# A change to a kernel

A Trainium2 kernel in raw Bass. Each change is traced through the code before it is run; then its result is given, and at the end why.

## The inputs

From the reference program:

~~~python
kernel_name = 'mk_seq_postln_d1_jaxref_r4_7253f3'
~~~

The reference program's inputs, by name, type and shape:

~~~text
L0_attn_x: float32 [8, 1024, 256]
L0_attn_Wq: float32 [256, 256]
L0_attn_bq: float32 [256]
L0_attn_Wk: float32 [256, 256]
L0_attn_bk: float32 [256]
L0_attn_Wv: float32 [256, 256]
L0_attn_bv: float32 [256]
L0_attn_Wo: float32 [256, 256]
L0_attn_bo: float32 [256]
L0_attn_ln_g: float32 [256]
L0_attn_ln_b: float32 [256]
L0_ffn_ln1_g: float32 [256]
L0_ffn_ln1_b: float32 [256]
L0_ffn_w1: float32 [1024, 256]
L0_ffn_b1: float32 [1024]
L0_ffn_ln2_g: float32 [1024]
L0_ffn_ln2_b: float32 [1024]
L0_ffn_w2: float32 [256, 1024]
L0_ffn_b2: float32 [256]
~~~

## The kernel

This version passes the check below. Parts that the changes do not touch are left out, as marked.

~~~python
from contextlib import ExitStack
import numpy as np
import concourse.bass as bass
from concourse import mybir
F32 = mybir.dt.float32
F32R = mybir.dt.float32r
ALU = mybir.AluOpType
ACT = mybir.ActivationFunctionType
AX_X = mybir.AxisListType.X
P = 128
EPS = 1e-5
ROUNDER = 1.5 * 2.0 ** 23
VEC = {}
# ... lines 14 to 16 left out
    VEC[_name] = (_at, _n)
# ... lines 18 to 20 left out
def wait_for(eng, semaphore, count):
    if not isinstance(count, int) or count > 0:
        eng.wait_ge(semaphore, count)
class Kept:
    def __init__(self, nc, ctx, C, F):
        def sb(name, shape, dt=F32):
            return ctx.enter_context(nc.sbuf_tensor(name, shape, dt))
        self.vecs = sb("vecs", [P, NVEC])
        self.rows = sb("rows", [P, len(ROW), C])
        self.ident = sb("ident", [P, P])
        self.ones = sb("ones", [P, P])
        T = F * (C // P) // C
        parts = [sb(name, [P, T * C], F32R) for name in ("x_hi_then_t1", "x_lo_then_t2")]
        self.xt_hi, self.xt_lo = (v[:].rearrange("p (t c) -> p t c", c=C) for v in parts)
        self.t1 = parts[0][:].rearrange("p (a f) -> p a f", f=F)
        self.t2 = parts[1][:].rearrange("p (m c) -> p m c", c=C)
        self.wstep = sb("wstep", [P, 2])
        self.bias1 = sb("bias1", [P, F // P])
        self.ff_u = sb("ff_u_row", [P, C])
        self.ff_c = sb("ff_c_row", [P, C])
def attention_phase(nc, kept, x_tok, x_chan, wq, wk, wv, wo, w1, w2, vecs_d, rows_d, ident_d, mask_d, x1_scratch):
    NB, _, T, C = x_tok.shape
    N = T * P
    CH = C // P
    D = 16
# ... lines 46 to 49 left out
    F = w1.shape[2]
    FC = F // P
    RW = C + P
    assert NB % 2 == 0 and CH == 2 and T == 8
    with ExitStack() as ctx:
        def sb(name, shape, dt=F32):
            return ctx.enter_context(nc.sbuf_tensor(name, shape, dt))
        def sem(name):
            return ctx.enter_context(nc.semaphore(name))
        ring = ctx.enter_context(nc.psum_tensor("ring", [P, 4, 512], F32))
# ... lines 60 to 75 left out
        vecs, rows, ident, ones = kept.vecs, kept.rows, kept.ident, kept.ones
# ... lines 77 to 85 left out
        u_row = sb("u_row", [P, C])
# ... lines 87 to 109 left out
        veZ = sb("veZ", [P, T])
# ... lines 111 to 113 left out
        rsZ = sb("rsZ", [P, T])
        nmr = sb("nmr", [P, T])
        nhalf = sb("nhalf", [P, T])
# ... lines 117 to 147 left out
        z_ok, z_mean, z_sq, z_var, z_eps, z_rstd, z_fin, x1_ok = (
            sem(s) for s in ("z_ok", "z_mean", "z_sq", "z_var", "z_eps", "z_rstd", "z_fin", "x1_ok"))
        q_tree = sem("q_tree")
        x1_out = sem("x1_out")
        def vec(name, c):
            return vecs[:, VEC[name][0] + c:VEC[name][0] + c + 1]
# ... lines 154 to 175 left out
        def _(sp):
# ... lines 177 to 187 left out
            def step(b, i, par, has_prev2, has_prev, has_k, has_next, has_next2):
                fixed = isinstance(b, int)
                pb2, nb, nb2 = (b + d if fixed else sp.snap(b + d) for d in (-2, 1, 2))
                if has_next2:
                    sp.wait_ge(xc_lo_ok, b + 2)
                    sp.dma_start(xc[:], x_chan[bass.ds(nb2, 1)].rearrange("o p c n -> (o p) c n")
                                 ).then_inc(xc_in, 16)
                if has_prev2:
                    store(pb2, b - 2)
                if not has_next2 and has_next:
                    sp.wait_ge(pt_tr, PAIRS * (NB - 1))
                    for n, w in enumerate((w1, w2)):
                        sp.dma_start(f_raw[n], w.rearrange("p a f -> p (a f)")).then_inc(f_in, 16)
                if has_next:
                    if has_prev:
                        sp.wait_ge(z_ok, T * b)
                    sp.dma_start(xt[:, 1 - par], x_tok[bass.ds(nb, 1)].rearrange("o p t c -> (o p) t c")
                                 ).then_inc(xt_in[1 - par], 16)
            def store(row, b):
                for g in range(NG):
                    sp.wait_ge(x1_ok, T * b + GROUP * (g + 1))
                    sp.dma_start(x1_scratch[bass.ds(row, 1), :, g * GROUP:(g + 1) * GROUP].rearrange(
                        "o p t c -> (o p) t c"), z[:, g * GROUP:(g + 1) * GROUP]).then_inc(x1_out, 16)
# ... lines 211 to 214 left out
        def _(pool):
# ... lines 216 to 243 left out
            def norm_rstd(b, g):
                gs = slice(g * GROUP, (g + 1) * GROUP)
                n = NG * b + g + 1
                pool.wait_ge(z_sq, T * b + GROUP * (g + 1))
                nc.gpsimd.tensor_tensor(vaZ[:, gs], zss[:, gs], inv_c[:, gs], ALU.mult).then_inc(z_var, 1)
                pool.wait_ge(z_var, n)
                nc.gpsimd.tensor_tensor(veZ[:, gs], vaZ[:, gs], eps[:, gs], ALU.add).then_inc(z_eps, 1)
                pool.wait_ge(z_eps, n)
                nc.gpsimd.tensor_tensor(rsZ[:, gs], veZ[:, gs], nhalf[:, gs], ALU.pow).then_inc(z_rstd, 1)
                pool.wait_ge(z_rstd, n)
                nc.gpsimd.tensor_tensor(nmr[:, gs], znm[:, gs], rsZ[:, gs], ALU.mult).then_inc(z_fin, 1)
                nc.gpsimd.tensor_tensor(vaZ[:, gs], vaZ[:, gs], rsZ[:, gs], ALU.mult).then_inc(z_fin, 1)
                pool.wait_ge(z_fin, 4 * n - 2)
                nc.gpsimd.tensor_tensor(vaZ[:, gs], vaZ[:, gs], rsZ[:, gs], ALU.mult).then_inc(z_fin, 1)
                pool.wait_ge(z_fin, 4 * n - 1)
                nc.gpsimd.tensor_tensor(z[:, gs, C], vaZ[:, gs], eps[:, gs], ALU.add).then_inc(z_fin, 1)
# ... lines 260 to 278 left out
            def step(b, i, par, has_prev2, has_prev, has_k, has_next, has_next2):
                if has_k:
                    tok_lo(b, par)
                    tok_c(b, par)
                if has_next:
                    q_denominator(b + 1, 1 - par, 0)
                if has_next2:
                    chan_lo(b + 2, par)
                if has_prev:
                    attention_rstd(b - 1, 0)
                if has_next:
                    q_denominator(b + 1, 1 - par, 1)
                if has_prev:
                    attention_rstd(b - 1, 1)
                if has_next:
                    q_normalise(b + 1, 1 - par, 0)
                    q_normalise(b + 1, 1 - par, 1)
                if has_prev:
                    norm_rstd(b - 1, 0)
                    norm_rstd(b - 1, 1)
            batches(pool, step)
        @block.scalar
        def _(act):
# ... lines 302 to 341 left out
            def normalise(b, g):
                act.wait_ge(z_fin, 4 * (NG * b + g + 1))
                for t in range(g * GROUP, (g + 1) * GROUP):
                    nc.scalar.activation(z[:, t, 0:C], z[:, t, 0:C], ACT.Identity, bias=nmr[:, t:t + 1],
                                         scale=rsZ[:, t:t + 1]).then_inc(x1_ok, 1)
# ... lines 347 to 356 left out
            def step(b, i, par, has_prev2, has_prev, has_k, has_next, has_next2):
# ... lines 358 to 409 left out
        def _(dve):
# ... lines 411 to 436 left out
            def q_centre(b, par, v):
                dve.wait_ge(q_mm, PAIRS * b + v + 1)
                src = q_bank(v).rearrange("p (h d) -> p h d", d=D)
# ... lines 440 to 448 left out
            def ternary_scales():
# ... lines 450 to 453 left out
                nc.vector.reciprocal(wscale[:], wmean[:]).then_inc(f_scale, 1)
                dve.wait_ge(f_scale, 1)
                nc.vector.reciprocal(kept.wstep[:], wscale[:]).then_inc(f_step, 1)
# ... lines 457 to 459 left out
            def ternary_top(n):
                dve.wait_ge(f_round, n + 1)
                nc.vector.tensor_scalar(f_raw[n], f_raw[n], ROUNDER, 1.0, ALU.subtract, ALU.min).then_inc(f_top, 1)
# ... lines 463 to 466 left out
            def folded_rows():
# ... lines 468 to 471 left out
                nc.vector.scalar_tensor_tensor(
                    out=kept.bias1[:], in0=bsum[:], scalar=kept.wstep[:, 0:1],
                    in1=vecs[:, VEC["b1"][0]:VEC["b1"][0] + FC], op0=ALU.mult, op1=ALU.add).then_inc(f_out, 1)
                dve.wait_ge(f_rows, 1)
                nc.vector.tensor_copy(kept.ff_u[:], qps[:, 0:C]).then_inc(f_out, 1)
                nc.vector.scalar_tensor_tensor(
                    out=kept.ff_c[:], in0=qps[:, C:2 * C], scalar=kept.wstep[:, 1:2], in1=rows[:, ROW["b2"]],
                    op0=ALU.mult, op1=ALU.add).then_inc(f_out, 1)
            def k_maximum(b, c):
                dve.wait_ge(k_mm, CH * b + c + 1)
                nc.vector.tensor_reduce(kmx[:, c:c + 1], ring[:, 2 * c:2 * c + 2].rearrange(
                    "p a n -> p (a n)"), AX_X, ALU.max).then_inc(k_max, 1)
# ... lines 484 to 489 left out
            def state(b):
                dve.wait_ge(s_mm, b + 1)
                for c in range(CH):
                    nc.vector.scalar_tensor_tensor(
                        out=s_f[:, c], in0=sps[:, c * C + c * P:c * C + (c + 1) * P], scalar=einv[:, c:c + 1],
                        in1=rows[:, ROW["bv"], c * P:(c + 1) * P], op0=ALU.mult, op1=ALU.add).then_inc(s_norm, 1)
                dve.wait_ge(s_norm, CH * (b + 1))
                for c in range(CH):
                    s0, s1 = s_cols(c)
                    nc.vector.tensor_tensor(r_f[:, c, s0:s1], s_f[:, c], mask[:], ALU.mult).then_inc(s_mask, 1)
                dve.wait_ge(s_mask, CH * (b + 1))
                for c in range(CH):
                    s0, s1 = s_cols(c)
                    nc.vector.tensor_reduce(srow[:, c:c + 1], r_f[:, c, s0:s1], AX_X, ALU.add).then_inc(s_sum, 1)
                dve.wait_ge(s_sum, CH * (b + 1))
                nc.vector.tensor_scalar(nmean[:], srow[:], -1.0 / C, None, ALU.mult).then_inc(s_mean, 1)
# ... lines 506 to 509 left out
            def projected(b):
                dve.wait_ge(m_mm, b + 1)
                dve.wait_ge(s_mean, b + 1)
                for c in range(CH):
                    m0, m1 = m_cols(c)
                    nc.vector.scalar_tensor_tensor(
                        out=r_f[:, c, m0:m1], in0=u_row[:], scalar=nmean[:, c:c + 1],
                        in1=sps[:, c * C:(c + 1) * C], op0=ALU.mult, op1=ALU.add).then_inc(m_cent, 1)
                dve.wait_ge(r_hi_ok, b + 1)
                split_lo(r_lo[:], r_f[:], r_hi[:]).then_inc(r_lo_ok, 1)
            def out_variance(b, g):
# ... lines 521 to 527 left out
                nc.vector.tensor_scalar(veA[:, gs], mvA[:, gs, 1], EPS, None, ALU.add).then_inc(a_eps, 1)
            def residual(b, par, g):
                dve.wait_ge(a_rstd, NG * b + g + 1)
                dve.wait_ge(xt_c_ok, b + 1)
                dve.wait_ge(y_out, T * b + GROUP * (g + 1))
                for t in range(g * GROUP, (g + 1) * GROUP):
                    nc.vector.scalar_tensor_tensor(
                        out=z[:, t, 0:C], in0=z[:, t, 0:C], scalar=rsA[:, t:t + 1],
                        in1=xt[:, par, t], op0=ALU.mult, op1=ALU.add, accum_out=zsum[:, t:t + 1]).then_inc(z_ok, 1)
                gs = slice(g * GROUP, (g + 1) * GROUP)
                dve.wait_ge(z_ok, T * b + GROUP * (g + 1))
                nc.vector.tensor_scalar(znm[:, gs], zsum[:, gs], -1.0 / C, None, ALU.mult).then_inc(z_mean, 1)
# ... lines 540 to 544 left out
            def pt_low(b, n):
# ... lines 546 to 548 left out
                split_lo(pt_lo[:, c, seg], ring[:, n], pt_hi[:, c, seg]).then_inc(pt_lo_ok, 1)
# ... lines 550 to 569 left out
            for g in range(NG):
                dve.wait_ge(q_exp, g + 1)
                nc.vector.tensor_reduce(qsum[:, g], qw[:, 0, g * GROUP:(g + 1) * GROUP].rearrange(
                    "p t (h d) -> p (t h) d", d=D), AX_X, ALU.add).then_inc(q_sum, 1)
                q_inverse(0, g)
            def folded_rows_out():
                dve.wait_ge(rows_mm, 1)
                nc.vector.tensor_copy(u_row[:], sps[:, 0:C]).then_inc(rows_ok, 1)
                nc.vector.tensor_tensor(c_row[:], aps[:, 0, 0:C], rows[:, ROW["bo"]], ALU.add).then_inc(rows_ok, 1)
            def step(b, i, par, has_prev2, has_prev, has_k, has_next, has_next2):
# ... lines 580 to 621 left out
                if has_k:
                    et_low(b, 0)
                    dve.wait_ge(k_exp, CH * (b + 1))
                    nc.vector.reciprocal(einv[:], esum[:]).then_inc(e_inv, CH)
# ... lines 626 to 652 left out
        def _(pe):
# ... lines 654 to 665 left out
            def ternary_folds():
                pe.wait_ge(f_tern, 2)
                j = VEC["ln1_b"][0]
                for m in range(FC):
                    for c in range(CH):
                        last = nc.tensor.matmul(sps[:, 2 * m:2 * m + 2], kept.t1[:, c, m * P:(m + 1) * P],
                                                vparts[:, j + c], start=(m == 0 and c == 0), stop=(c == CH - 1),
                                                skip_group_check=True)
# ... lines 674 to 683 left out
            def q_product(b, par, v):
# ... lines 685 to 689 left out
                for h in range(2):
# ... lines 691 to 694 left out
                    for c in range(CH):
                        ts = slice(t * P, (t + 1) * P)
                        for k, (a, w) in enumerate(split3(xc_hi[:, par, c, ts], xc_lo[:, par, c, ts],
                                                          w_hi[:, 0, c], w_lo[:, 0, c])):
                            last = nc.tensor.matmul(out, a, w, start=False, stop=(c == CH - 1 and k == 2),
                                                    skip_group_check=True)
# ... lines 701 to 717 left out
            def state_product(b):
                pe.wait_ge(xe_lo_ok, b + 1)
                for d in range(CH):
                    for a in range(CH):
                        ds = slice(d * P, (d + 1) * P)
# ... lines 723 to 756 left out
            def state_sum(b, n):
# ... lines 758 to 760 left out
                for t in (2 * n, 2 * n + 1):
                    for a in range(CH):
                        as_ = slice(a * P, (a + 1) * P)
                        for k, (x, e) in enumerate(split3(xt_hi[:, t, as_], xt_lo[:, t, as_],
                                                          et_hi[:, t], et_lo[:, t])):
                            last = nc.tensor.matmul(
                                sps[:, a * C:(a + 1) * C], x, e, start=(t == 0 and a == 0 and k == 0),
                                stop=(t == T - 1 and k == 2), skip_group_check=True)
                if n == PAIRS - 1:
                    last.then_inc(xe_mm, 1)
            def q_transposes(b, par, g):
                for c in range(CH):
# ... lines 773 to 775 left out
                    for j in range(GROUP):
                        last = nc.tensor.transpose(ring[:, n, j * P:(j + 1) * P],
                                                   qw[:, par, g * GROUP + j, c * P:(c + 1) * P], ident[:])
                    last.then_inc(pt_tr, 1)
            def e_transposes(b, n):
                pe.wait_ge(pt_lo_ok, PAIRS * b + n + 1)
                for h in range(2):
                    for c in range(CH):
                        t = 2 * n + h
                        last = nc.tensor.transpose(ring[:, n, h * C + c * P:h * C + (c + 1) * P],
                                                   ek[:, c, t * P:(t + 1) * P], ident[:])
                last.then_inc(et_tr, 1)
            def step(b, i, par, has_prev2, has_prev, has_k, has_next, has_next2):
# ... lines 789 to 799 left out
                if isinstance(b, int) and b == 0:
# ... lines 801 to 817 left out
                        if h == 1 and has_k:
                            e_transposes(b, j)
                    if has_k:
                        q_transposes(b, par, h)
                if has_k:
                    state_sum(b, 0)
                    e_transposes(b, 2)
                    state_sum(b, 1)
                    e_transposes(b, 3)
                    state_sum(b, 2)
                    state_sum(b, 3)
            batches(pe, step)
            ternary_folds()
def feed_forward_phase(nc, kept, x1_scratch, out):
    NB, _, T, _ = x1_scratch.shape
    FC, C = kept.t2.shape[1:]
    CH = C // P
    F = FC * P
# ... lines 836 to 869 stand in the diff
        rsH = sb("rsH", [P, TB])
        gain = sb("gain", [P, TB])
# ... lines 872 to 1179 stand in the diff
    x1 = nc.dram_tensor("x1_scratch", (NB, P, T, C + 1), F32, kind="Internal").ap()
    with ExitStack() as ctx:
        kept = Kept(nc, ctx, C, a["w1"].shape[2])
        attention_phase(nc, kept, a["x_tok"], a["x_chan"], a["wq"], a["wk"], a["wv"], a["wo"], a["w1"], a["w2"],
                        a["vecs"], a["rows"], a["ident"], a["mask"], x1)
        feed_forward_phase(nc, kept, x1, out)
def kernel(**inputs):
    import concourse.bacc as _bacc
    from concourse.bass_utils import run_bass_kernel_spmd as _run
    g = {k: np.asarray(v) for k, v in inputs.items()}
    x = g["L0_attn_x"]
    B, N, C = x.shape
    T = N // P
    x_tok = x.reshape(B, P, T, C)
    def kxn(w):
        wt = w.T
        return np.ascontiguousarray(wt.reshape(wt.shape[0] // P, P, wt.shape[1]).transpose(1, 0, 2))
    def col(v):
        return v.reshape(-1, P).T
    vec_of = {"bk": "L0_attn_bk", "ln_g": "L0_attn_ln_g", "ln_b": "L0_attn_ln_b", "ln1_g": "L0_ffn_ln1_g",
              "ln1_b": "L0_ffn_ln1_b", "b1": "L0_ffn_b1", "ln2_g": "L0_ffn_ln2_g", "ln2_b": "L0_ffn_ln2_b"}
    row_of = {"bq": "L0_attn_bq", "bv": "L0_attn_bv", "bo": "L0_attn_bo", "b2": "L0_ffn_b2"}
    head = np.arange(P) // 16
    arrays = {
# ... lines 1204 to 1206 left out
        "wo": kxn(g["L0_attn_Wo"]), "w1": kxn(g["L0_ffn_w1"]), "w2": kxn(g["L0_ffn_w2"]),
        "vecs": np.concatenate([col(g[vec_of[n]]) for n in VEC], axis=1),
        "rows": np.broadcast_to(np.stack([g[row_of[n]] for n in ROW])[None], (P, len(ROW), C)),
        "ident": np.eye(P, dtype=np.float32),
# ... lines 1211 to 1220 left out
~~~

## The check

Each version is built for the chip and then run in the instruction-level simulator with its race detector on. The run must end, and the outputs must be finite and agree with the reference within bounds. A version can fail by a data race, a semaphore race, a deadlock, NaN or inf, wrong values, a read of memory that it has not written, or a refusal by the build. The simulator fills memory that was never written with NaN and refuses most reads of bytes that still belong to an earlier tile. The race detector takes semaphore waits and drains, with what follows from them, as order. Queue order serves between TensorE's matmuls and transposes, except in the row-tile case below; on another engine it does not order a compute instruction's write after an earlier compute instruction's read, whatever the distance. It also counts as data races, when nothing orders them, two engines on one PSUM bank and 32-partition quadrant, reads included; two matmuls from different row tiles of one tiling mode into one bank and quadrant; and two Pool instructions in which different Q7 cores both read or both write the same 16 partitions, the cores being counted from each operand's start partition. A wait on an engine's compute instruction covers its earlier compute instructions. Most reads of SBUF or PSUM bytes last written under another tensor's name are refused, padding included.

## Change 1, to the kernel above

~~~diff
--- before.py
+++ after.py
@@ -836,34 +836,38 @@
     TB = 4
     TOK = TB * P
     NK = NB * T // TB
+    RING = 3
     DEPTH = 4
-    LAG = 3
-    POOL_SQ = 3
-    assert NK % 2 == 0 and T == 2 * TB
+    LAG = 4
+    POOL_SQ = 4
+    XB = 4
+    assert T == 2 * TB and FC == 2 * LAG
     with ExitStack() as ctx:
         def sb(name, shape, dt=F32):
             return ctx.enter_context(nc.sbuf_tensor("ff_" + name, shape, dt))
         def sem(name):
             return ctx.enter_context(nc.semaphore("ff_" + name))
-        hps = ctx.enter_context(nc.psum_tensor("hps", [P, 2, TOK], F32))
-        tps = ctx.enter_context(nc.psum_tensor("tps", [P, 2, TOK], F32))
-        yps = ctx.enter_context(nc.psum_tensor("yps", [P, 2, TB, C], F32))
-        x1 = sb("x1", [P, 2, TB, C + 1])
+        hps = ctx.enter_context(nc.psum_tensor("hps", [P, RING, TOK], F32))
+        tps = ctx.enter_context(nc.psum_tensor("tps", [P, TOK], F32))
+        yps = ctx.enter_context(nc.psum_tensor("yps", [P, TB, 512], F32))
+        x1 = sb("x1", [P, XB, TB, C + 1])
         x1c = sb("x1c", [P, 2, TB, C])
         xn = sb("xn", [P, TB, C])
         ht_hi, ht_lo = sb("ht_hi", [P, 2, CH, TOK], F32R), sb("ht_lo", [P, 2, CH, TOK], F32R)
-        gel = sb("gel", [P, FC, TOK])
         sq = sb("sq", [P, FC, TOK])
         a_hi, a_lo = sb("a_hi", [P, DEPTH, TOK], F32R), sb("a_lo", [P, DEPTH, TOK], F32R)
-        acc = sb("acc", [P, 2, 2, TOK])
-        accp = sb("accp", [P, TOK])
+        accp, accd = sb("accp", [P, TOK]), sb("accd", [P, TOK])
         z = sb("z", [P, 2, TB, C])
         t1, t2, vecs, ident, wstep, bias1 = kept.t1, kept.t2, kept.vecs, kept.ident, kept.wstep, kept.bias1
         u_row, c_row = kept.ff_u, kept.ff_c
+        w2 = sb("w2", [P, FC, C + 2], F32R)
+        g_hi = sb("g_hi", [P, FC], F32R)
+        flat, g_safe, g_all, g_inv, rho, sig = (sb(n, [P, FC]) for n in
+                                                ("flat", "g_safe", "g_all", "g_inv", "rho", "sig"))
         rs1 = sb("rs1", [P, TB])
         bnZ, mvZ, veZ, rsZ = sb("bnZ", [P, TB, 6]), sb("mvZ", [P, TB, 2]), sb("veZ", [P, TB]), sb("rsZ", [P, TB])
         nmr = sb("nmr", [P, TB])
-        sums = sb("sums", [P, 2 * TB])
+        sums = sb("sums", [P, TB])
         nmu = sb("nmu", [P, TB])
         msq = sb("msq", [P, TB])
         var = sb("var", [P, TB])
@@ -872,308 +876,350 @@
         yc = sb("yc", [P, TB, C])
         nhalf = sb("nhalf", [P, TB])
         fence = sb("fence", [P, 1])
-        x1_in = [sem(f"x1_in{n}") for n in range(2)]
+        x1_in = [sem(f"x1_in{n}") for n in range(XB)]
         half_ok = sem("half_ok")
+        g_step, w2_ok, s_ok = sem("g_step"), sem("w2_ok"), sem("s_ok")
         n_rstd, n_ok = sem("n_rstd"), sem("n_ok")
         x1c_ok = sem("x1c_ok")
         ht_tr, ht_hi_ok, ht_lo_ok = (sem(s) for s in ("ht_tr", "ht_hi_ok", "ht_lo_ok"))
         h_mm, gelu_ok, hi_ok, lo_ok, sq_ok = (sem(s) for s in ("h_mm", "gelu_ok", "hi_ok", "lo_ok", "sq_ok"))
         y_mm = sem("y_mm")
-        sum_g, sum_p, sum_q = sem("sum_g"), sem("sum_p"), sem("sum_q")
+        sum_p, sum_d = sem("sum_p"), sem("sum_d")
         r_tr, r_sum, r_mean, r_sq, r_var, r_eps, r_rstd, r_gain = (
             sem(s) for s in ("r_tr", "r_sum", "r_mean", "r_sq", "r_var", "r_eps", "r_rstd", "r_gain"))
         yc_ok, z_ok, z_stat, z_var, z_eps, z_rstd, z_nmr, o_ok = (
             sem(s) for s in ("yc_ok", "z_ok", "z_stat", "z_var", "z_eps", "z_rstd", "z_nmr", "o_ok"))
         o_out = [sem(f"o_out{n}") for n in range(2)]
-        Q_ADDS = FC - POOL_SQ
         P_ADDS = POOL_SQ - 1
+        D_ADDS = FC - POOL_SQ
         def vec(name, c):
             return vecs[:, VEC[name][0] + c:VEC[name][0] + c + 1]
-        def blocks(eng, body):
-            for par in range(2):
-                body(par, 0, par, par == 0, False)
-            with eng.Fori(1, NK // 2 - 1) as i:
-                for par in range(2):
-                    body(2 * i + par, i, par, False, False)
-            for par in range(2):
-                body(NK - 2 + par, NK // 2 - 1, par, False, par == 1)
-        def before2(k):
-            return not isinstance(k, int) or k >= 2
+        def ring(k, m):
+            return hps[:, (FC * k + m) % RING]
         block = ctx.enter_context(nc.Block())
         @block.sync
         def _(sp):
-            sp.dma_start(x1[:, 0], x1_scratch[0, :, 0:TB]).then_inc(x1_in[0], 16)
-            def step(k, i, par, first, last):
-                if not last:
-                    if not first:
-                        sp.wait_ge(n_ok, TB * k)
-                        sp.wait_ge(x1c_ok, k)
-                    src = x1_scratch[bass.ds(i, 1), :, TB:T] if par == 0 else x1_scratch[bass.ds(i + 1, 1), :, 0:TB]
-                    sp.dma_start(x1[:, 1 - par], src.rearrange("o p t c -> (o p) t c")).then_inc(x1_in[1 - par], 16)
-                if before2(k):
-                    store(sp, k - 2, i - 1, par)
-            def store(sp, k, i, par):
-                dst = out.rearrange("b p t c -> (b p) t c")[bass.ds(i * P, P), par * TB:(par + 1) * TB]
+            def load(k):
+                sp.dma_start(x1[:, k % XB], x1_scratch[k // 2, :, (k % 2) * TB:(k % 2 + 1) * TB]
+                             ).then_inc(x1_in[k % XB], 16)
+            def store(k):
+                dst = out[k // 2, :, (k % 2) * TB:(k % 2 + 1) * TB]
                 sp.wait_ge(o_ok, TB * (k + 1))
-                sp.dma_start(dst, z[:, par]).then_inc(o_out[par], 16)
-            blocks(sp, step)
-            for par in range(2):
-                store(sp, NK - 2 + par, NK // 2 - 1, par)
+                sp.dma_start(dst, z[:, k % 2]).then_inc(o_out[k % 2], 16)
+            for k in range(XB):
+                load(k)
+            for k in range(NK):
+                if k + XB < NK:
+                    sp.wait_ge(n_ok, TB * (k + 1))
+                    sp.wait_ge(x1c_ok, k + 1)
+                    load(k + XB)
+                if k >= 2:
+                    store(k - 2)
+            store(NK - 2)
+            store(NK - 1)
             for par in range(2):
                 sp.wait_ge(o_out[par], 8 * NK)
         @block.gpsimd
         def _(pool):
             nc.gpsimd.memset(nhalf[:], -0.5).then_inc(half_ok, 1)
             pool.wait_ge(half_ok, 1)
-            def pow_half(o, v, ready, n, done):
-                pool.wait_ge(ready, n)
-                nc.gpsimd.tensor_tensor(o[:], v[:], nhalf[:], ALU.pow).then_inc(done, 1)
-            def keep_residual(k, par, n):
-                pool.wait_ge(x1_in[par], 16 * n)
-                if not (isinstance(k, int) and k < 2):
-                    pool.wait_ge(z_ok, TB * (k - 1))
-                nc.gpsimd.tensor_tensor(x1c[:, par], x1[:, par, :, 0:C],
+            def norm_rstd(k):
+                pool.wait_ge(x1_in[k % XB], 16 * (k // XB + 1))
+                wait_for(pool, n_ok, TB * k)
+                nc.gpsimd.tensor_tensor(rs1[:], x1[:, k % XB, :, C], nhalf[:], ALU.pow).then_inc(n_rstd, 1)
+            def hidden_rstd(k):
+                pool.wait_ge(r_eps, k + 1)
+                nc.gpsimd.tensor_tensor(rsH[:], var[:], nhalf[:], ALU.pow).then_inc(r_rstd, 1)
+            def out_rstd(k):
+                pool.wait_ge(z_eps, k + 1)
+                wait_for(pool, o_ok, TB * k)
+                nc.gpsimd.tensor_tensor(rsZ[:], veZ[:], nhalf[:], ALU.pow).then_inc(z_rstd, 1)
+            def keep_residual(k):
+                pool.wait_ge(x1_in[k % XB], 16 * (k // XB + 1))
+                wait_for(pool, z_ok, TB * (k - 1))
+                nc.gpsimd.tensor_tensor(x1c[:, k % 2], x1[:, k % XB, :, 0:C],
                                         c_row[:].rearrange("p (o c) -> p o c", o=1).to_broadcast([P, TB, C]),
                                         ALU.add).then_inc(x1c_ok, 1)
-            def norm_rstd(k, par, n):
-                pool.wait_ge(x1_in[par], 16 * n)
-                wait_for(pool, n_ok, TB * k)
-                nc.gpsimd.tensor_tensor(rs1[:], x1[:, par, :, C], nhalf[:], ALU.pow).then_inc(n_rstd, 1)
-            norm_rstd(0, 0, 1)
-            def step(k, i, par, first, last):
-                if not last:
-                    norm_rstd(k + 1, 1 - par, i + 1 + par)
-                for m in range(1, FC):
-                    pool.wait_ge(gelu_ok, FC * k + m + 1)
-                    if m > 1:
-                        pool.wait_ge(sum_g, (FC - 1) * k + m - 1)
-                    elif not (isinstance(k, int) and k < 2):
-                        pool.wait_ge(r_tr, k - 1)
-                    a = gel[:, 0] if m == 1 else acc[:, par, 0]
-                    nc.gpsimd.tensor_tensor(acc[:, par, 0], a, gel[:, m], ALU.add).then_inc(sum_g, 1)
-                    if 1 <= m < POOL_SQ:
-                        pool.wait_ge(sq_ok, FC * k + m + 1)
-                        if m > 1:
-                            pool.wait_ge(sum_p, P_ADDS * k + m - 1)
-                        elif not first:
-                            pool.wait_ge(sum_q, Q_ADDS * k)
-                        a = sq[:, 0] if m == 1 else accp[:]
-                        nc.gpsimd.tensor_tensor(accp[:], a, sq[:, m], ALU.add).then_inc(sum_p, 1)
-                    if m == 3 and not first:
-                        pow_half(rsH, var, r_eps, k, r_rstd)
-                    if m == 5:
-                        keep_residual(k, par, i + 1)
-                    if m == 7 and not first:
-                        wait_for(pool, o_ok, TB * (k - 1))
-                        pow_half(rsZ, veZ, z_eps, k, z_rstd)
-            blocks(pool, step)
-            pow_half(rsH, var, r_eps, NK, r_rstd)
-            pool.wait_ge(o_ok, TB * (NK - 1))
-            pow_half(rsZ, veZ, z_eps, NK, z_rstd)
+            def square_sum(k, m):
+                pool.wait_ge(sq_ok, FC * k + m + 1)
+                if m > 1:
+                    pool.wait_ge(sum_p, P_ADDS * k + m - 1)
+                else:
+                    wait_for(pool, sum_d, D_ADDS * k)
+                a = sq[:, 0] if m == 1 else accp[:]
+                nc.gpsimd.tensor_tensor(accp[:], a, sq[:, m], ALU.add).then_inc(sum_p, 1)
+            norm_rstd(0)
+            norm_rstd(1)
+            for k in range(NK):
+                square_sum(k, 1)
+                if k >= 2:
+                    out_rstd(k - 2)
+                square_sum(k, 2)
+                if k + 2 < NK:
+                    norm_rstd(k + 2)
+                square_sum(k, 3)
+                keep_residual(k)
+                if k >= 1:
+                    hidden_rstd(k - 1)
+            out_rstd(NK - 2)
+            hidden_rstd(NK - 1)
+            out_rstd(NK - 1)
         @block.scalar
         def _(act):
-            def ht_high(k, par):
-                for c in range(CH):
-                    act.wait_ge(ht_tr, CH * k + c + 1)
-                    nc.scalar.activation(ht_hi[:, par, c], tps[:, c], ACT.Copy, scale=vec("ln1_g", c)
-                                         ).then_inc(ht_hi_ok, 1)
-            def normalise_out(k, par, h):
-                act.wait_ge(z_nmr, k + 1)
-                for t in range(h * TB // 2, (h + 1) * TB // 2):
-                    nc.scalar.activation(z[:, par, t], z[:, par, t], ACT.Identity, bias=nmr[:, t:t + 1],
-                                         scale=rsZ[:, t:t + 1]).then_inc(o_ok, 1)
-            ht_high(0, 0)
-            def gelu(k, m, first):
+            def ht_high(k, c):
+                act.wait_ge(ht_tr, CH * k + c + 1)
+                nc.scalar.activation(ht_hi[:, k % 2, c], tps[:], ACT.Copy, scale=vec("ln1_g", c)
+                                     ).then_inc(ht_hi_ok, 1)
+            def gelu(k, m):
                 act.wait_ge(h_mm, FC * k + m + 1)
-                if not first:
-                    act.wait_ge(lo_ok, FC * (k - 1) + m + 1)
-                    act.wait_ge(sum_g, (FC - 1) * (k - 1) + max(m, 1))
-                nc.scalar.activation(gel[:, m], hps[:, m % 2], ACT.Gelu, bias=bias1[:, m:m + 1],
+                nc.scalar.activation(ring(k, m), ring(k, m), ACT.Gelu, bias=bias1[:, m:m + 1],
                                      scale=wstep[:, 0:1]).then_inc(gelu_ok, 1)
-            def high_and_square(k, m, first):
-                act.wait_ge(gelu_ok, FC * k + m + 1)
-                if m >= DEPTH or not first:
-                    act.wait_ge(y_mm, FC * k + m - DEPTH + 1)
-                nc.scalar.activation(a_hi[:, m % DEPTH], gel[:, m], ACT.Copy, scale=vec("ln2_g", m)
+            def high_and_square(k, m):
+                n = FC * k + m
+                act.wait_ge(gelu_ok, n + 1)
+                wait_for(act, y_mm, n - DEPTH + 1)
+                nc.scalar.activation(a_hi[:, m % DEPTH], ring(k, m), ACT.Copy, scale=rho[:, m:m + 1]
                                      ).then_inc(hi_ok, 1)
-                if not first:
-                    if m < POOL_SQ:
-                        act.wait_ge(sum_p, P_ADDS * (k - 1) + max(m, 1))
-                    else:
-                        act.wait_ge(sum_q, Q_ADDS * (k - 1) + max(m - POOL_SQ, 1))
-                nc.scalar.activation(sq[:, m], gel[:, m], ACT.Square).then_inc(sq_ok, 1)
-            def step(k, i, par, first, last):
+                if m < POOL_SQ:
+                    wait_for(act, sum_p, P_ADDS * (k - 1) + max(m, 1))
+                else:
+                    wait_for(act, sum_d, D_ADDS * (k - 1) + max(m - POOL_SQ, 1))
+                nc.scalar.activation(sq[:, m], ring(k, m), ACT.Square).then_inc(sq_ok, 1)
+            for m in range(FC):
+                act.wait_ge(g_step, 1)
+                nc.scalar.activation(w2[:, m, 0:C], t2[:, m].bitcast(F32), ACT.Copy,
+                                     scale=g_hi[:, m:m + 1].bitcast(F32)).then_inc(w2_ok, 1)
+            for c in range(CH):
+                ht_high(0, c)
+            act.wait_ge(g_step, 6)
+            for k in range(NK):
                 for m in range(FC):
-                    gelu(k, m, first)
+                    gelu(k, m)
                     if m > 0:
-                        high_and_square(k, m - 1, first)
-                    elif not first:
-                        high_and_square(k - 1, FC - 1, isinstance(k, int) and k == 1)
-                    if m in (3, 5) and before2(k):
-                        normalise_out(k - 2, par, (m - 3) // 2)
-                    if m == 4 and not last:
-                        ht_high(k + 1, 1 - par)
-            blocks(act, step)
-            high_and_square(NK - 1, FC - 1, False)
-            for par in range(2):
-                for h in range(2):
-                    normalise_out(NK - 2 + par, par, h)
+                        high_and_square(k, m - 1)
+                    elif k > 0:
+                        high_and_square(k - 1, FC - 1)
+                    if m in (2, 4) and k + 1 < NK:
+                        ht_high(k + 1, m // 2 - 1)
+            high_and_square(NK - 1, FC - 1)
         @block.vector
         def _(dve):
-            def norm_apply(k, par):
+            def split_gain():
+                g = vecs[:, VEC["ln2_g"][0]:VEC["ln2_g"][0] + FC]
+                nc.vector.tensor_copy(g_hi[:], g).then_inc(g_step, 1)
+                dve.wait_ge(g_step, 1)
+                nc.vector.tensor_scalar(flat[:], g_hi[:].bitcast(F32), 0.0, None, ALU.is_equal).then_inc(g_step, 1)
+                dve.wait_ge(g_step, 2)
+                nc.vector.tensor_tensor(g_safe[:], g_hi[:].bitcast(F32), flat[:], ALU.add).then_inc(g_step, 1)
+                nc.vector.tensor_tensor(g_all[:], g, flat[:], ALU.add).then_inc(g_step, 1)
+                dve.wait_ge(g_step, 4)
+                nc.vector.reciprocal(g_inv[:], g_safe[:]).then_inc(g_step, 1)
+                dve.wait_ge(g_step, 5)
+                nc.vector.tensor_tensor(rho[:], g_all[:], g_inv[:], ALU.mult).then_inc(g_step, 1)
+                dve.wait_ge(g_step, 6)
+                nc.vector.reciprocal(flat[:], rho[:]).then_inc(g_step, 1)
+                dve.wait_ge(g_step, 7)
+                nc.vector.tensor_scalar(sig[:], flat[:], -1.0 / F, None, ALU.mult).then_inc(g_step, 1)
+                dve.wait_ge(g_step, 8)
+                nc.vector.tensor_copy(w2[:, :, C], sig[:]).then_inc(s_ok, 1)
+                dve.wait_ge(s_ok, 1)
+                nc.vector.tensor_tensor(w2[:, :, C + 1], sig[:], w2[:, :, C].bitcast(F32), ALU.subtract
+                                        ).then_inc(s_ok, 1)
+            def norm_apply(k):
                 dve.wait_ge(n_rstd, k + 1)
-                if not (isinstance(k, int) and k == 0):
-                    dve.wait_ge(ht_tr, CH * k)
+                wait_for(dve, ht_tr, CH * k)
                 for t in range(TB):
-                    nc.vector.tensor_scalar(xn[:, t], x1[:, par, t, 0:C], rs1[:, t:t + 1], None, ALU.mult
+                    nc.vector.tensor_scalar(xn[:, t], x1[:, k % XB, t, 0:C], rs1[:, t:t + 1], None, ALU.mult
                                             ).then_inc(n_ok, 1)
-            def ht_low(k, par):
-                for c in range(CH):
-                    dve.wait_ge(ht_hi_ok, CH * k + c + 1)
+            def ht_low(k, c):
+                dve.wait_ge(ht_hi_ok, CH * k + c + 1)
+                nc.vector.scalar_tensor_tensor(
+                    out=ht_lo[:, k % 2, c], in0=tps[:], scalar=vec("ln1_g", c),
+                    in1=ht_hi[:, k % 2, c].bitcast(F32), op0=ALU.mult, op1=ALU.subtract).then_inc(ht_lo_ok, 1)
+            def act_low(k, m):
+                dve.wait_ge(hi_ok, FC * k + m + 1)
+                nc.vector.scalar_tensor_tensor(
+                    out=a_lo[:, m % DEPTH], in0=ring(k, m), scalar=rho[:, m:m + 1],
+                    in1=a_hi[:, m % DEPTH].bitcast(F32), op0=ALU.mult, op1=ALU.subtract).then_inc(lo_ok, 1)
+            def square_sum(k, m):
+                n = D_ADDS * k + m - POOL_SQ
+                dve.wait_ge(sq_ok, FC * k + m + 1)
+                if m > POOL_SQ + 1:
+                    dve.wait_ge(sum_d, n - 1)
+                else:
+                    wait_for(dve, r_tr, k)
+                a = sq[:, POOL_SQ] if m == POOL_SQ + 1 else accd[:]
+                nc.vector.tensor_tensor(accd[:], a, sq[:, m], ALU.add).then_inc(sum_d, 1)
+            def square_total(k):
+                dve.wait_ge(sum_d, D_ADDS * (k + 1) - 1)
+                dve.wait_ge(sum_p, P_ADDS * (k + 1))
+                nc.vector.tensor_tensor(accd[:], accd[:], accp[:], ALU.add).then_inc(sum_d, 1)
+            def centre_y(k):
+                dve.wait_ge(y_mm, FC * (k + 1))
+                nc.vector.tensor_reduce(nmu[:], yps[:, :, C:C + 2], AX_X, ALU.add).then_inc(r_mean, 1)
+                dve.wait_ge(r_mean, k + 1)
+                for t in range(TB):
                     nc.vector.scalar_tensor_tensor(
-                        out=ht_lo[:, par, c], in0=tps[:, c], scalar=vec("ln1_g", c),
-                        in1=ht_hi[:, par, c].bitcast(F32), op0=ALU.mult, op1=ALU.subtract).then_inc(ht_lo_ok, 1)
+                        out=yc[:, t], in0=u_row[:], scalar=nmu[:, t:t + 1], in1=yps[:, t, 0:C],
+                        op0=ALU.mult, op1=ALU.add).then_inc(yc_ok, 1)
+                nc.vector.tensor_tensor(msq[:], nmu[:], nmu[:], ALU.mult).then_inc(r_sq, 1)
             def hidden_stats(k):
                 dve.wait_ge(r_tr, k + 1)
-                nc.vector.tensor_reduce(sums[:], tps[:].rearrange("p a (t n) -> p (a t) n", n=P), AX_X, ALU.add
+                nc.vector.tensor_reduce(sums[:], tps[:].rearrange("p (t n) -> p t n", n=P), AX_X, ALU.add
                                         ).then_inc(r_sum, 1)
                 dve.wait_ge(r_sum, k + 1)
-                nc.vector.tensor_scalar(nmu[:], sums[:, 0:TB], -1.0 / F, None, ALU.mult).then_inc(r_mean, 1)
-                dve.wait_ge(r_mean, k + 1)
-                nc.vector.tensor_tensor(msq[:], nmu[:], nmu[:], ALU.mult).then_inc(r_sq, 1)
                 dve.wait_ge(r_sq, k + 1)
-                nc.vector.scalar_tensor_tensor(out=var[:], in0=sums[:, TB:2 * TB], scalar=1.0 / F, in1=msq[:],
+                nc.vector.scalar_tensor_tensor(out=var[:], in0=sums[:], scalar=1.0 / F, in1=msq[:],
                                                op0=ALU.mult, op1=ALU.subtract).then_inc(r_var, 1)
                 dve.wait_ge(r_var, k + 1)
                 nc.vector.tensor_scalar(var[:], var[:], 0.0, EPS, ALU.max, ALU.add).then_inc(r_eps, 1)
-            def centre_y(k, par):
-                dve.wait_ge(y_mm, FC * (k + 1))
-                for t in range(TB):
-                    nc.vector.scalar_tensor_tensor(
-                        out=yc[:, t], in0=u_row[:], scalar=nmu[:, t:t + 1], in1=yps[:, par, t],
-                        op0=ALU.mult, op1=ALU.add).then_inc(yc_ok, 1)
-            def residual(k, par, uses):
+            def residual(k):
                 dve.wait_ge(r_rstd, k + 1)
                 nc.vector.tensor_scalar(gain[:], rsH[:], wstep[:, 1:2], None, ALU.mult).then_inc(r_gain, 1)
                 dve.wait_ge(r_gain, k + 1)
                 dve.wait_ge(yc_ok, TB * (k + 1))
                 dve.wait_ge(x1c_ok, k + 1)
-                if not (isinstance(uses, int) and uses == 0):
-                    dve.wait_ge(o_out[par], 16 * uses)
+                wait_for(dve, o_out[k % 2], 16 * (k // 2))
                 for t in range(TB):
                     nc.vector.scalar_tensor_tensor(
-                        out=z[:, par, t], in0=yc[:, t], scalar=gain[:, t:t + 1], in1=x1c[:, par, t],
+                        out=z[:, k % 2, t], in0=yc[:, t], scalar=gain[:, t:t + 1], in1=x1c[:, k % 2, t],
                         op0=ALU.mult, op1=ALU.add).then_inc(z_ok, 1)
-            def out_stats(k, par):
+            def out_stats(k):
                 for t in range(TB):
                     dve.wait_ge(z_ok, TB * k + t + 1)
-                    nc.vector.bn_stats(bnZ[:, t], z[:, par, t]).then_inc(z_stat, 1)
+                    nc.vector.bn_stats(bnZ[:, t], z[:, k % 2, t]).then_inc(z_stat, 1)
                 dve.wait_ge(z_stat, TB * (k + 1))
                 nc.vector.memset(fence[:], 0.0)
                 for t in range(TB):
                     nc.vector.bn_aggr(mvZ[:, t], bnZ[:, t]).then_inc(z_var, 1)
                 dve.wait_ge(z_var, TB * (k + 1))
                 nc.vector.tensor_scalar(veZ[:], mvZ[:, :, 1], EPS, None, ALU.add).then_inc(z_eps, 1)
-            def out_bias(k):
+            def normalise_out(k):
                 dve.wait_ge(z_rstd, k + 1)
-                if not (isinstance(k, int) and k == 0):
-                    dve.wait_ge(o_ok, TB * k)
                 nc.vector.scalar_tensor_tensor(out=nmr[:], in0=mvZ[:, :, 0], scalar=-1.0, in1=rsZ[:],
                                                op0=ALU.mult, op1=ALU.mult).then_inc(z_nmr, 1)
-            norm_apply(0, 0)
-            ht_low(0, 0)
-            def step(k, i, par, first, last):
-                for m in range(FC):
-                    dve.wait_ge(hi_ok, FC * k + m + 1)
-                    nc.vector.scalar_tensor_tensor(
-                        out=a_lo[:, m % DEPTH], in0=gel[:, m], scalar=vec("ln2_g", m),
-                        in1=a_hi[:, m % DEPTH].bitcast(F32), op0=ALU.mult, op1=ALU.subtract).then_inc(lo_ok, 1)
-                    if m > POOL_SQ:
-                        j = m - POOL_SQ
-                        dve.wait_ge(sq_ok, FC * k + m + 1)
-                        if j > 1:
-                            dve.wait_ge(sum_q, Q_ADDS * k + j - 1)
-                        a = sq[:, POOL_SQ] if j == 1 else acc[:, par, 1]
-                        nc.vector.tensor_tensor(acc[:, par, 1], a, sq[:, m], ALU.add).then_inc(sum_q, 1)
-                    if m == 1 and before2(k):
-                        out_bias(k - 2)
-                    if m == 0 and not last:
-                        norm_apply(k + 1, 1 - par)
-                    if m == 1 and not first:
-                        hidden_stats(k - 1)
-                    if m == 2 and not first:
-                        centre_y(k - 1, 1 - par)
-                    if m == 3 and not first:
-                        residual(k - 1, 1 - par, i if par == 1 else i - 1)
-                    if m == 4 and not last:
-                        ht_low(k + 1, 1 - par)
-                    if m == 5 and not first:
-                        out_stats(k - 1, 1 - par)
-                dve.wait_ge(sum_q, Q_ADDS * (k + 1) - 1)
-                dve.wait_ge(sum_p, P_ADDS * (k + 1))
-                nc.vector.tensor_tensor(acc[:, par, 1], acc[:, par, 1], accp[:], ALU.add).then_inc(sum_q, 1)
-            blocks(dve, step)
-            out_bias(NK - 2)
+                dve.wait_ge(z_nmr, k + 1)
+                for t in range(TB):
+                    nc.vector.tensor_scalar(z[:, k % 2, t], z[:, k % 2, t], rsZ[:, t:t + 1], nmr[:, t:t + 1],
+                                            ALU.mult, ALU.add).then_inc(o_ok, 1)
+            split_gain()
+            norm_apply(0)
+            for c in range(CH):
+                ht_low(0, c)
+            norm_apply(1)
+            for k in range(NK):
+                act_low(k, 0)
+                if k >= 1:
+                    square_total(k - 1)
+                    centre_y(k - 1)
+                act_low(k, 1)
+                if k + 1 < NK:
+                    ht_low(k + 1, 0)
+                if k >= 2:
+                    normalise_out(k - 2)
+                act_low(k, 2)
+                act_low(k, 3)
+                if k + 1 < NK:
+                    ht_low(k + 1, 1)
+                act_low(k, 4)
+                if k >= 1:
+                    hidden_stats(k - 1)
+                act_low(k, 5)
+                square_sum(k, 5)
+                if k + 2 < NK:
+                    norm_apply(k + 2)
+                act_low(k, 6)
+                square_sum(k, 6)
+                if k >= 1:
+                    residual(k - 1)
+                act_low(k, 7)
+                square_sum(k, 7)
+                if k >= 1:
+                    out_stats(k - 1)
+            square_total(NK - 1)
+            centre_y(NK - 1)
+            normalise_out(NK - 2)
             hidden_stats(NK - 1)
-            centre_y(NK - 1, 1)
-            residual(NK - 1, 1, NK // 2 - 1)
-            out_stats(NK - 1, 1)
-            out_bias(NK - 1)
+            residual(NK - 1)
+            out_stats(NK - 1)
+            normalise_out(NK - 1)
         @block.tensor
         def _(pe):
-            def transposes(k):
+            def transposes(k, c):
                 pe.wait_ge(n_ok, TB * (k + 1))
+                if c > 0:
+                    pe.wait_ge(ht_lo_ok, CH * k + c)
+                else:
+                    wait_for(pe, r_sum, k - 1)
+                for t in range(TB):
+                    last = nc.tensor.transpose(tps[:, t * P:(t + 1) * P], xn[:, t, c * P:(c + 1) * P], ident[:])
+                last.then_inc(ht_tr, 1)
+            def sum_transposes(k):
+                pe.wait_ge(sum_d, D_ADDS * (k + 1))
+                if k + 2 < NK:
+                    pe.wait_ge(ht_lo_ok, CH * (k + 3))
+                else:
+                    pe.wait_ge(ht_lo_ok, CH * NK)
+                    wait_for(pe, r_sum, k)
+                for t in range(TB):
+                    last = nc.tensor.transpose(tps[:, t * P:(t + 1) * P], accd[:, t * P:(t + 1) * P], ident[:])
+                last.then_inc(r_tr, 1)
+            def first(k, m):
+                n = FC * k + m
+                if m == 0:
+                    pe.wait_ge(ht_hi_ok, CH * (k + 1))
+                    pe.wait_ge(ht_lo_ok, CH * (k + 1))
+                wait_for(pe, sq_ok, n - RING + 1)
+                wait_for(pe, lo_ok, n - RING + 1)
                 for c in range(CH):
-                    for t in range(TB):
-                        last = nc.tensor.transpose(tps[:, c, t * P:(t + 1) * P], xn[:, t, c * P:(c + 1) * P],
-                                                   ident[:])
-                    last.then_inc(ht_tr, 1)
-            def sum_transposes(k, par):
-                pe.wait_ge(sum_g, (FC - 1) * (k + 1))
-                pe.wait_ge(sum_q, Q_ADDS * (k + 1))
-                for a in range(2):
-                    for t in range(TB):
-                        last = nc.tensor.transpose(tps[:, a, t * P:(t + 1) * P], acc[:, par, a, t * P:(t + 1) * P],
-                                                   ident[:])
-                last.then_inc(r_tr, 1)
-            def second(k, m, par):
+                    for j, h in enumerate((ht_hi, ht_lo)):
+                        mm = nc.tensor.matmul(ring(k, m), t1[:, c, m * P:(m + 1) * P], h[:, k % 2, c],
+                                              start=(c == 0 and j == 0), stop=(c == CH - 1 and j == 1))
+                mm.then_inc(h_mm, 1)
+            def second(k, m):
                 pe.wait_ge(hi_ok, FC * k + m + 1)
                 pe.wait_ge(lo_ok, FC * k + m + 1)
-                if m == 0 and not (isinstance(k, int) and k < 2):
-                    pe.wait_ge(yc_ok, TB * (k - 1))
                 for t in range(TB):
-                    for n, a in enumerate((a_hi, a_lo)):
-                        last = nc.tensor.matmul(yps[:, par, t], a[:, m % DEPTH, t * P:(t + 1) * P], t2[:, m],
-                                                start=(m == 0 and n == 0 and t % 2 == 0),
-                                                stop=(m == FC - 1 and n == 1), skip_group_check=True)
+                    if m == 0:
+                        wait_for(pe, yc_ok, TB * (k - 1) + t + 1)
+                    for j, a in enumerate((a_hi, a_lo)):
+                        last = nc.tensor.matmul(yps[:, t, 0:C + 2], a[:, m % DEPTH, t * P:(t + 1) * P], w2[:, m],
+                                                start=(m == 0 and j == 0), stop=(m == FC - 1 and j == 1))
                 last.then_inc(y_mm, 1)
-            transposes(0)
-            def step(k, i, par, first, last):
-                for m in range(FC):
-                    if m == 0:
-                        pe.wait_ge(ht_hi_ok, CH * (k + 1))
-                        pe.wait_ge(ht_lo_ok, CH * (k + 1))
-                    if m >= 2 or not first:
-                        pe.wait_ge(gelu_ok, FC * k + m - 1)
-                    for c in range(CH):
-                        for n, h in enumerate((ht_hi, ht_lo)):
-                            mm = nc.tensor.matmul(hps[:, m % 2], t1[:, c, m * P:(m + 1) * P], h[:, par, c],
-                                                  start=(c == 0 and n == 0), stop=(c == CH - 1 and n == 1))
-                    mm.then_inc(h_mm, 1)
-                    if m >= LAG:
-                        second(k, m - LAG, par)
-                    elif not first:
-                        second(k - 1, FC + m - LAG, 1 - par)
-                    if m == 2 and not first:
-                        sum_transposes(k - 1, 1 - par)
-                    if m == 4 and not last:
-                        if not first:
-                            pe.wait_ge(r_sum, k)
-                        transposes(k + 1)
-            blocks(pe, step)
-            for m in range(FC - LAG, FC):
-                second(NK - 1, m, 1)
-            sum_transposes(NK - 1, 1)
+            for c in range(CH):
+                transposes(0, c)
+            for k in range(NK):
+                first(k, 0)
+                if k >= 1:
+                    second(k - 1, 4)
+                first(k, 1)
+                if k + 1 < NK:
+                    transposes(k + 1, 0)
+                if k >= 1:
+                    second(k - 1, 5)
+                    second(k - 1, 6)
+                first(k, 2)
+                if k >= 1:
+                    second(k - 1, 7)
+                first(k, 3)
+                if k + 1 < NK:
+                    transposes(k + 1, 1)
+                first(k, 4)
+                if k == 0:
+                    pe.wait_ge(w2_ok, FC)
+                    pe.wait_ge(s_ok, 2)
+                second(k, 0)
+                first(k, 5)
+                if k >= 1:
+                    sum_transposes(k - 1)
+                second(k, 1)
+                first(k, 6)
+                second(k, 2)
+                first(k, 7)
+                second(k, 3)
+            for m in range(4, FC):
+                second(NK - 1, m)
+            sum_transposes(NK - 1)
 _INS = ["x_tok", "x_chan", "wq", "wk", "wv", "wo", "w1", "w2", "vecs", "rows", "ident", "mask"]
 def program(nc, a, out):
     NB, _, T, C = a["x_tok"].shape
~~~

### Trace

1. The hunks, in the diff's order.
- Constants: RING=3, LAG=4, POOL_SQ=4, XB=4; the assert fixes FC=8. With C=256, TOK=512.
- PSUM: `hps` takes 3 banks, `tps` 1, `yps` 4 (a bank per token tile).
- SBUF: `gel` and `acc` go; `accd`, `w2`, `g_hi`, `rho`, `sig` and similar come; `x1` has 4 slots.
- Semaphores: `g_step`, `w2_ok`, `s_ok`, `sum_d` are new; `sum_g` and `sum_q` go.
- SP: loads and stores are unrolled, loads up to 4 blocks ahead.
- Pool: square sums 1 to 3, the three pow steps and the residual copy.
- ACT: Gelu in place in PSUM; high part and square read PSUM; `w2` is built here.
- DVE: gain split, low part from PSUM, square sums 5 to 7, means from two `yps` columns, output normalisation.
- PE: new order of `first`, `second`, transposes and sum transposes.

2. Space. PSUM is 3+1+4 = 8 banks, exactly the 8 that exist. SBUF loses `gel` 16384 and `acc` 8192 bytes per partition; it gains `x1` 8224, `accd` 2048, `w2` 8256 and six or so small tiles. The sum falls. A `yps` output of 258 fp32 is 1032 bytes, inside one bank.

3. Gain split. `g_step` counts 1 copy, 2 `flat`, 3 `g_safe`, 4 `g_all`, 5 `g_inv`, 6 `rho`, 7 the second `flat`, 8 `sig`. Can the second `flat` overwrite bytes still being read? Its readers are counts 3 and 4, and `dve.wait_ge(g_step, 4)` has passed. ACT reads `g_hi` after 1 and `rho` after 6. PE waits `w2_ok` 8 and `s_ok` 2, so all 258 columns of each `w2[:, m]` are written first. Arithmetic: rho·g_hi is about g, and sig·rho is -1/F, so column C plus column C+1 gives minus the mean. This closes.

4. Ring reuse by PE. `first(0,3)` has n=3 and writes bank 0; it waits `sq_ok` 1 and `lo_ok` 1, that is, the square and the low part of unit 0. Gelu and the high part precede the square on ACT and are covered. A middle unit, n=12, waits for 10, which is unit 9 in the same bank 0. PE against the readers closes.

5. The readers among themselves. Unit 0, bank 0, all 128 partitions. ACT issues `gelu(0,0)`, then `gelu(0,1)`, then `high_and_square(0,0)`:
`nc.scalar.activation(a_hi[:, m % DEPTH], ring(k, m), ACT.Copy, ...).then_inc(hi_ok, 1)`, and after it
`nc.scalar.activation(sq[:, m], ring(k, m), ACT.Square).then_inc(sq_ok, 1)`.
DVE issues `act_low(0,0)`: `dve.wait_ge(hi_ok, FC * k + m + 1)`, that is `hi_ok` 1, and then `in0=ring(k, m)`.
Is anything between the Square and the low part? The Square comes after the increment that frees DVE. Its only wait is `wait_for(act, sum_p, P_ADDS * (k - 1) + max(m, 1))`; for k=0, m=0 that is 3·(-1)+1 = -2, so `wait_for` emits nothing. `act_low` waits on nothing that includes `sq_ok`, and the Square does not wait on `lo_ok`. From `hi_ok` 1 on, ACT reads bank 0 for the Square while DVE reads bank 0 for the low part.

6. Could a later or indirect wait order that pair? DVE's waits before `act_low(0,0)` are those of `norm_apply`, `ht_low` and `split_gain`, none of which follows the Square. `square_sum(0,5)`, the first DVE wait on `sq_ok`, comes after `act_low(0,5)`. On ACT, `y_mm` is waited first at unit 4 and speaks of unit 0 only, not of the unit at hand. For a middle unit, k=1, m=2: the Square waits `sum_p` 3·0+2 = 2, a Pool sum of the previous block; `act_low(1,2)` waits `hi_ok` 11. Again unordered, on bank 10 mod 3 = 1. The last unit of the last block has the same form. So every unit has the pair.

7. Are two reads harmless? The Trainium skill, on the PSUM page, says that a ScalarE read and a VectorE read of one bank and 32-partition quadrant collide like any other pair, raise `PSUM_COLLISION` and mostly return wrong data. The check counts them too, "reads included". The old code had `in0=gel[:, m]` and Square from `gel[:, m]`, both in SBUF, so the move into PSUM makes the conflict.

8. The `tps` bank, for the same question. `ht_high` is one ACT read and `ht_low` waits `ht_hi_ok` CH·k+c+1, its increment; the next transpose waits `ht_lo_ok`. `sum_transposes(k)` waits `ht_lo_ok` 2(k+3), and `transposes(k,0)` waits `r_sum` k-1. Ordered; this closes.

9. `yps`. `second(k,0)` waits `yc_ok` TB·(k-1)+t+1 per bank; the mean reduction over all four banks comes before the first `yc` on DVE, and `r_mean` has been waited. DVE may still read bank t+1 while PE writes bank t, different banks. This closes.

10. Progress. k=0: PE `first(0,3)` needs unit 0, available. `transposes(1,0)` needs `n_ok` 8, from `norm_apply(1)`, issued before the DVE loop. `transposes(1,1)` needs `ht_lo_ok` 3, after ACT's `ht_high(1,0)` at m=2, which needs `h_mm` 3 and `ht_tr` 3. `hi` of unit 4 needs `y_mm` 1, and `second(0,0)` follows `first(0,4)`. k=1: DVE `centre_y(0)` needs `y_mm` 8, and `second(0,7)` follows `first(1,2)`, which needs units up to 7, all before it on DVE. `sum_transposes(0)` needs `sum_d` 4 (3 sums plus the total) and `ht_lo_ok` 6, both before `act_low(1,4)`. No cycle appears.

11. DVE reuse. `nmu` is rewritten after `yc_ok` was waited in `residual`; `yc` after `z_ok` in `out_stats`; `nmr` after `z_rstd`, whose Pool instruction waited `o_ok` TB·k. `accd` is rewritten after `r_tr` k. These close.

12. Weighing. The build sums and operands close, the waits progress, and values follow the same formula. The one fault is steps 5 to 7: ACT's Square and DVE's low part on one `hps` bank, unordered from the first unit and on every schedule. The forecast is a data race of the PSUM bank kind, met at unit 0.

Verdict before the run: it fails with a data race (chance of passing: 4 in 100).

### Result

The version failed with a data race.

~~~text
PsumBankConflict: PSUM bank conflict (core 0): DVE READ(hps) and the earlier Activation READ(hps) both use PSUM bank 0, partitions 0-31, and nothing orders them: the earlier instruction is Activation instruction #344 and engine DVE is only synchronized with Activation instructions through #343.
Prior Instruction I-4389 : ACT Activation out=[dt.float32@ff_sq_set:[[4096, 128], [1, 512]]] in=[dt.float32@hps_set:[[1536, 128], [1, 512]], 0, 1, 0] func=ActivationFunctionType.Square  update:S[ff_sq_ok]++1
Current Instruction I-5363 : DVE TensorScalarPtr wait:S[ff_hi_ok]>=1 out=[dt.float32r@ff_a_lo_set:[[2048, 128], [1, 512]]] in=[dt.float32@hps_set:[[1536, 128], [1, 512]], dt.float32@ff_rho_set:[[8, 128], [1, 1]], dt.float32@ff_a_hi_set:[[2048, 128], [1, 512]]] op0=AluOpType.mult reverse0=False op1=AluOpType.subtract reverse1=False apply_transpose=False is_tensor_scalar_addr=False is_scalar_tensor_tensor=True is_tensor_tensor_scan=False negate_second_output=False  update:S[ff_lo_ok]++1
~~~

## Trying a fix

Steps 5 to 7 found it: I-4389 (Square) and I-5363 (low part, waiting only `ff_hi_ok` 1) both read `hps` bank 0. `act_low` must wait on `sq_ok`. Separately, `transposes(2, 0)` waits `r_sum` 1 before its producer `sum_transposes(0)`: a hidden deadlock.

~~~diff
--- before.py
+++ after.py
@@ -1038,5 +1038,5 @@
                     in1=ht_hi[:, k % 2, c].bitcast(F32), op0=ALU.mult, op1=ALU.subtract).then_inc(ht_lo_ok, 1)
             def act_low(k, m):
-                dve.wait_ge(hi_ok, FC * k + m + 1)
+                dve.wait_ge(sq_ok, FC * k + m + 1)
                 nc.vector.scalar_tensor_tensor(
                     out=a_lo[:, m % DEPTH], in0=ring(k, m), scalar=rho[:, m:m + 1],
@@ -1151,5 +1151,5 @@
                     pe.wait_ge(ht_lo_ok, CH * k + c)
                 else:
-                    wait_for(pe, r_sum, k - 1)
+                    wait_for(pe, r_sum, k - 2)
                 for t in range(TB):
                     last = nc.tensor.transpose(tps[:, t * P:(t + 1) * P], xn[:, t, c * P:(c + 1) * P], ident[:])
~~~

The Square follows the high part on ACT, so its count orders both before the low part. Its own waits name sums of the previous block, already issued, so no cycle arises. In `tps` order, `sum_transposes(k - 3)` precedes `transposes(k, 0)`; its reader makes `r_sum` k-2, so that count suffices and can be reached. The main risk is another fault, in values or in a wait, that the early race hid. Chance of passing: 85 in 100.

The patched version passed the check.

The run confirms both edits together; neither was tested alone, and the patched version was not run on a chip. Both edits cure: the low part now follows ACT's last read of its bank, giving up only the overlap that was the fault. Issuing the Square before the Copy in `high_and_square` would also serve. One phrase is inexact: "its producer `sum_transposes(0)`". `hidden_stats(0)` raises `r_sum`, after waiting for `r_tr` from `sum_transposes(0)`.

## Why change 1 failed

The deciding rule is that two engines on one PSUM bank and 32-partition quadrant conflict when nothing orders them, reads included. The check states it, and the Trainium skill's PSUM page reports it measured for a ScalarE read with a VectorE read: `PSUM_COLLISION`, with mostly wrong data. On a chip, the kernel's results would be at risk whenever the two reads overlap.

In the earlier kernel both instructions read `gel[:, m]` in SBUF, so no bank was shared.

The second fault has its own rule: an engine's queue cannot pass a wait whose increment depends on a later instruction of that queue. The reuse of `tps` needs only the count of the bank's last preceding sum read, which is `r_sum` k-2 for `transposes(k, 0)`.

The trace in hindsight. Steps 5 to 7 decided it, with the reported pair and bank.

Step 10 is false: "No cycle appears". In block 1, `transposes(2, 0)` waits `r_sum` 1 (`wait_for(pe, r_sum, k - 1)`). That increment comes from `hidden_stats(0)`, which waits `r_tr` 1 from `sum_transposes(0)`, issued later on the same PE queue, after `first(1, 5)`. PE would stop there, a deadlock behind the race. It follows from the code; no run showed it. Step 8 quoted this wait and missed it.

Step 12 repeats the error: "the waits progress" and "The one fault".

The patched version lacks this second fault: its `r_sum, k - 2` asks for 0 in block 1, and in block 2 for 1, already produced in block 1. Its pass settles the space and operand doubts for the build.

To carry over. When an intermediate moves from SBUF to PSUM and two engines read it, check that the second engine's wait covers the first engine's last read of that bank, by a semaphore raised by that read or by a later compute instruction or drain of the first engine. When the order of an engine's queue is rewritten, check that each wait's producer does not depend on a later instruction of the same queue.
